# A change to a kernel

A Trainium2 kernel in raw Bass. Each change is traced through the code before it is run; then its result is given, and at the end why.

## The inputs

From the reference program:

~~~python
kernel_name = 'mk_adj_ffn_d1_adj_r2_4bbfc5'
~~~

The reference program's inputs, by name, type and shape:

~~~text
x: float32 [10000, 128]
adj: float32 [10000, 10000]
L0_gnn_item_feat: float32 [10000, 128]
L0_gnn_W_item: float32 [128, 128]
L0_gnn_b_item: float32 [128]
L0_gnn_W_user: float32 [128, 128]
L0_gnn_b_user: float32 [128]
L0_ffn_gate_w: float32 [128, 8]
L0_ffn_gate_b: float32 [8]
L0_ffn_w1: float32 [8, 128, 512]
L0_ffn_b1: float32 [8, 512]
L0_ffn_w2: float32 [8, 512, 128]
L0_ffn_b2: float32 [8, 128]
~~~

## The kernel

This version passes the check below. Parts that the changes do not touch are left out, as marked.

~~~python
from contextlib import ExitStack
import concourse.bass as bass
from concourse import mybir
ALU = mybir.AluOpType
ACT = mybir.ActivationFunctionType
AX = mybir.AxisListType
F32 = mybir.dt.float32
F32R = mybir.dt.float32r
U32 = mybir.dt.uint32
HID = 128
USERS = 10000
ITEMS = 10000
TILES = 4
TP = 125
BLOCK = TILES * TP
BLOCKS = USERS // BLOCK
FULL = ITEMS // 128
REM = ITEMS - FULL * 128
# ... lines 19 to 29 left out
EARLY = 2
assert sum(SIZES) == CHUNKS and GMAX <= 4 and BLOCKS * BLOCK == USERS
EXPERTS = 8
FF = 512
FC = FF // 128
CAP = -(-5 * USERS // (4 * EXPERTS))
SLOT_P = 98
UNIT = 4 * SLOT_P
UNITS_E = -(-CAP // UNIT)
SLOTS_E = UNITS_E * UNIT
SLOTS = EXPERTS * SLOTS_E
# ... lines 41 to 46 left out
LAG_IN, LAG_MID, LAG_Y, LAG_OUT = 1, 2, 3, 4
YRING = 4
REC = 132
C_GATE, C_RSTD, C_NB, C_TOK = 128, 129, 130, 131
# ... lines 51 to 57 left out
W2 = FC * HID + FC + 1
COLS = {}
_at = 0
for _name, _n in (("ident", 128), ("tri", TP), ("rev", TILES * EXPERTS), ("tok", 2 * TILES),
                  ("w_user", HID), ("gate_w", EXPERTS), ("gate_b", TILES * EXPERTS),
                  ("run_at", 1), ("run_no", EXPERTS), ("edge_of", EXPERTS),
                  ("starts", RUNS), ("edge_no", 1), ("edge_at", 1), ("b_user", 1),
                  ("expert_no", EXPERTS), ("unit_end", BODY)):
# ... lines 66 to 72 stand in the diff
            return ctx.enter_context(nc.sbuf_tensor(name, shape, dt))
        def sem(name):
            return ctx.enter_context(nc.semaphore(name))
        cst = sb("cst", [128, NCONST])
        def const(name, rows=128):
            a, b = COLS[name]
            return cst[0:rows, a:b]
        ident = const("ident")
# ... lines 81 to 83 left out
        h_raw = nc.alloc_sbuf_tensor_at("h_raw", [128, CHUNKS * HID], F32, offset=h_at)
        raw_at = nc.sbuf_base
        raw = sb("raw", [128, RAW, GMAX * BLOCK])
# ... lines 87 to 93 stand in the diff
        w_item, b_item = gnn[:, 0:HID], gnn[:, HID:2 * HID]
        late = sb("late", [128, 2 * TILES * REC])
        rec = late[0:TP, :].rearrange("p (q j c) -> p q j c", q=2, j=TILES)
# ... lines 97 to 100 left out
        st = sb("st", [TP, TILES, 6])
        mv = sb("mv", [TP, TILES, 2])
        ve = sb("ve", [TP, TILES])
        xst = sb("xst", [TP, TILES, 6])
        xmv = sb("xmv", [TP, TILES, 2])
        xve = sb("xve", [TP, TILES])
# ... lines 107 to 110 left out
        lg = sb("lg", [TP, TILES, EXPERTS])
# ... lines 112 to 157 left out
        def in_h_lo(at, n):
            return h_lo[:, at:at + 2 * n].rearrange("p (r n) -> p r n", r=2)
        SORT_AT = 16 * HID
# ... lines 161 to 167 left out
        order = sb("order", [1, EXPERTS], U32)
        landed_at = sb("landed_at", [1, BODY], U32)
        bank = [ctx.enter_context(nc.psum_tensor(f"bank{i}", [128, 512], F32)) for i in range(8)]
        acc = bank[0:2]
        ps_gnn, ps_x, _, ps_h0, ps_h1 = bank[2:7]
        ps_logit = bank[7][0:TP, 2 * EXPERTS:(2 + TILES) * EXPERTS].rearrange("p (j e) -> p j e", j=TILES)
        ps_count = bank[7][0:TP, 0:EXPERTS]
        ps_total = bank[7][0:TP, EXPERTS:2 * EXPERTS]
        ps_h = [ps_h0, ps_h1]
        ps_mid = [bank[0], bank[2], bank[3], bank[1]]
        ps_in, ps_y, ps_out = bank[4], bank[5], bank[6]
# ... lines 179 to 185 left out
        scattered = [sem(f"scattered{i}") for i in range(2)]
        passed_on = [sem(f"passed_on{i}") for i in range(2)]
# ... lines 188 to 200 left out
        x_var = sem("x_var")
        x_rstd = sem("x_rstd")
        x_norm = sem("x_norm")
        xl_ready = sem("xl_ready")
# ... lines 205 to 219 stand in the diff
        run_ready = sem("run_ready")
        count_done = sem("count_done")
        slots_ready = sem("slots_ready")
        dve_chain = sem("dve_chain")
# ... lines 224 to 246 left out
        class Chain:
            def __init__(self, eng, s, per):
                self.eng, self.s, self.per, self.n, self.base = eng, s, per, 0, 0
            def round(self, r):
                assert self.n in (0, self.per), (self.n, self.per)
                self.n, self.base = 0, r * self.per
            def did(self, ins):
                ins.then_inc(self.s, 1)
                self.n += 1
            def link(self, ins):
                self.did(ins)
                self.eng.wait_ge(self.s, self.base + self.n)
# ... lines 259 to 275 left out
        def has(at, lag, first=EARLY):
            return at is None or first <= at - lag < UNITS
        def is_last(b, of=1):
            return isinstance(b, int) and b >= BLOCKS - of
# ... lines 280 to 294 left out
        def _(sp):
            def load_items(g):
# ... lines 297 to 300 left out
                sp.dma_start(items[:, g % 2, 0:b - a], items_t[:, a:b]).then_inc(items_loaded[g % 2], 16)
            def body(i, q):
                b = i * 2 + q
                fixed = isinstance(b, int)
                for g in range(GROUPS):
# ... lines 306 to 315 left out
                    if last:
                        rem_b = adj_r[b] if fixed else adj_r[bass.ds(b, 1), :, :].rearrange("o p n -> (o p) n")
                        sp.dma_start(raw[0:PACK, g % RAW, n:n + BLOCK], rem_b).then_inc(raw_loaded[g % RAW], 16)
# ... lines 319 to 325 left out
            sp.dma_start(cst[:, :], consts).then_inc(consts_loaded, 16)
            sp.dma_start(gnn[:, 0:2 * HID], item_consts).then_inc(consts_loaded, 16)
# ... lines 328 to 342 left out
            def load_rec(n):
                at = expert[n // UNITS_E] * (SLOTS_E // 4) + n % UNITS_E * SLOT_P
# ... lines 345 to 347 left out
                if n < EARLY:
                    sp.wait_ge(scattered[0], ALL_OF_17)
                    sp.wait_ge(scattered[1], ALL_OF_17 - TILES * 16)
                elif n < BODY:
                    for q in range(2):
                        sp.wait_ge(scattered[q], enough[n])
                elif n == BODY:
                    for q in range(2):
                        sp.wait_ge(scattered[q], ALL_LANDED)
                sp.dma_start(recq[:, n % BODY, :, :].rearrange("p j c -> p (j c)"),
                             rec_units[bass.ds(at, SLOT_P), :]).then_inc(recq_loaded[n % BODY], 16)
            def store_last_x1():
                sp.wait_ge(x1_ready, BLOCKS)
                sp.dma_start(out[(BLOCKS - 1) * BLOCK:USERS, :].rearrange("(p j) d -> p j d", j=TILES),
                             rec[:, 1, :, 0:HID]).then_inc(stored, 16)
# ... lines 363 to 373 left out
            sp.wait_ge(passed_on[0], BLOCKS // 2 * TILES * 16)
            sp.wait_ge(passed_on[1], (BLOCKS // 2 - 1) * TILES * 16)
# ... lines 376 to 379 left out
        def _(act):
            x_rows = x.rearrange("(r j) d -> r (j d)", j=TILES)
            parts = ((0, 112), (112, TP))
# ... lines 383 to 390 stand in the diff
                m = n - HID if g == GROUPS - 1 else n
                last = nc.scalar.copy(h_hi[:, a:a + m], h_raw[:, a:a + m])
                if m < n:
                    last = nc.scalar.copy(h_hi[0:REM, a + m:a + n], h_raw[0:REM, a + m:a + n])
                last.then_inc(h_hi_ready, 1)
            def high(b, g):
                act.wait_ge(raw_loaded[g % RAW], loads(b, g))
                if not isinstance(b, int) or b > 0 or g >= HI_RING:
                    act.wait_ge(hi_used, b * GROUPS + g - HI_RING + 1)
                    act.wait_ge(lo_ready, b * GROUPS + g - HI_RING + 1)
                if g == HI_RING - 1 and (not isinstance(b, int) or b > 0):
                    act.wait_ge(lo_used, b * GROUPS)
                m, n = full_cols(g), group_cols(g)
                last = nc.scalar.copy(a_hi[:, g % HI_RING, 0:m], raw[:, g % RAW, 0:m])
                if m < n:
                    last = nc.scalar.copy(a_hi[0:PACK, g % HI_RING, m:n], raw[0:PACK, g % RAW, m:n])
                last.then_inc(hi_ready, 1)
# ... lines 408 to 442 stand in the diff
            def body(i, q):
                b = i * 2 + q
                fixed = isinstance(b, int)
                for g in range(GROUPS):
                    high(b, g)
                    if fixed and b == 0 and g + 1 < GROUPS:
# ... lines 449 to 479 stand in the diff
            blocks(act, body)
            def bias_of(k, col):
                return wb2[:, k // UNITS_E % 2, FC * HID + col:FC * HID + col + 1]
            def split_w1(i, k):
                e = i * 2 + k // UNITS_E
                act.wait_ge(weights_loaded[k // UNITS_E], (i + 1) * 32)
                if not isinstance(i, int):
                    act.wait_ge(mid_done, (e - 1) * (UNITS_E * FC))
                nc.scalar.copy(w1_hi[:, k // UNITS_E, :], wb1[:, k // UNITS_E, :]).then_inc(w1_hi_ready, 1)
            def normalize_slots(i, k):
                n = i * BODY + k
                act.wait_ge(recq_loaded[k], (i + 1) * 16)
                if not isinstance(i, int) or n >= 2:
                    act.wait_ge(x2q_turned, n - 1)
                for j in range(4):
                    last = nc.scalar.activation(x2q[:, k % 2, j, :], recq[:, k, j, 0:HID], ACT.Identity,
                                                scale=recq[:, k, j, C_RSTD:C_RSTD + 1],
                                                bias=recq[:, k, j, C_NB:C_NB + 1])
                last.then_inc(x2q_ready, 1)
            def slots_high(i, k):
                n = i * BODY + k
                act.wait_ge(x2q_turned, n + 1)
                if not isinstance(i, int) or n >= 2:
                    act.wait_ge(mid_done, (n - 1) * FC)
                nc.scalar.copy(x2q_hi[:, k % 2, :], ps_in[:, 0:UNIT]).then_inc(x2q_hi_ready, 1)
            def take_mid(i, k):
# ... lines 506 to 508 left out
                for f in range(FC):
                    act.wait_ge(mid_done, n * FC + f + 1)
                    nc.scalar.activation(hm[:, k % 2, f, :], ps_mid[f][:, 0:UNIT], ACT.Relu,
                                         bias=bias_of(k, f)).then_inc(hm_ready, 1)
            def take_y(i, k):
                n = i * BODY + k
                act.wait_ge(y_done, n + 1)
                if not isinstance(i, int) or n >= 2:
                    act.wait_ge(y_turned, n - 1)
                nc.scalar.activation(yT[:, k % 2, :], ps_y[:, 0:UNIT], ACT.Identity,
                                     bias=bias_of(k, FC)).then_inc(yT_ready, 1)
            split_w1(0, 0)
            normalize_slots(0, 0)
            normalize_slots(0, 1)
            slots_high(0, 0)
# ... lines 524 to 541 stand in the diff
                if has(at, LAG_Y):
                    take_y(i, k - LAG_Y)
            steps(act, step)
# ... lines 545 to 551 stand in the diff
            rev = const("rev", TP).rearrange("p (j e) -> p j e", j=TILES)
            gate_b = const("gate_b", TP).rearrange("p (j e) -> p j e", j=TILES)
            def each(t):
                return t[:, :].unsqueeze(2).broadcast_to([TP, TILES, EXPERTS])
            def h_bias(g):
# ... lines 557 to 559 left out
                last = v.tensor_tensor(h_raw[:, a:a + m * HID].rearrange("p (c d) -> p c d", d=HID),
                                       ps_h[g % 2][:, 0:m * HID].rearrange("p (c d) -> p c d", d=HID),
                                       b_item.unsqueeze(1).broadcast_to([128, m, HID]), ALU.add)
# ... lines 563 to 584 left out
            def variance(rows_of, stats, means, out_var, own_chain, done):
                for j in range(TILES):
                    last = v.bn_stats(stats[:, j, :], rows_of[:, j, 0:HID])
                own_chain.did(last)
                wait_on_dve(dve, own_chain.s, own_chain.base + own_chain.n)
                for j in range(TILES):
                    last = v.bn_aggr(means[:, j, :], stats[:, j, :])
                own_chain.link(last)
                v.tensor_scalar(out_var[:, :].unsqueeze(2), means[:, :, 1:2], EPS, None,
                                ALU.add).then_inc(done, 1)
            def x_variance(i, q):
# ... lines 596 to 602 stand in the diff
                    dve.wait_ge(xl_ready, b)
# ... lines 604 to 631 stand in the diff
            def pick(n):
                dve.wait_ge(shifted, n + 1)
                chain.link(v.scalar_tensor_tensor(out=wmask[:, :, :], in0=lgm[:, :, :], scalar=0.0, in1=rev,
                                                  op0=ALU.is_ge, op1=ALU.mult))
                chain.link(v.tensor_reduce(best[:, :], wmask[:, :, :], AX.X, ALU.max))
                chain.link(v.tensor_tensor(oh[:, :, :], rev, each(best), ALU.is_equal))
                chain.did(v.tensor_copy(run[:, 0, :], oh[:, 0, :]))
                chain.link(v.tensor_tensor(run[:, 1, :], oh[:, 0, :], oh[:, 1, :], ALU.add))
                chain.link(v.tensor_tensor(run[:, 2, :], run[:, 1, :], oh[:, 2, :], ALU.add))
                v.tensor_tensor(run[:, 3, :], run[:, 2, :], oh[:, 3, :], ALU.add).then_inc(run_ready, 1)
            def find_unused():
# ... lines 643 to 649 left out
                v.tensor_tensor(clear_runs[:, :], used[:, :], const("run_no", RUNS),
                                ALU.add).then_inc(clear_runs_ready, 1)
            def find_edges():
                dve.wait_ge(hi_used, (BLOCKS - 1) * GROUPS + 4)
                unused_chain.link(v.tensor_scalar(begun[:, :], const("starts", EDGE), edge[:, :], None, ALU.is_lt))
                unused_chain.link(v.tensor_reduce(runs_begun[:, :], begun[:, :], AX.X, ALU.add))
                unused_chain.did(v.tensor_scalar(edge_no[:, :], runs_begun[:, :], float(RUN), const("edge_no", EDGE),
                                                 ALU.mult, ALU.add))
                unused_chain.link(v.tensor_scalar(edge_slot[:, :], runs_begun[:, :], float(RUN),
                                                  const("edge_at", EDGE), ALU.mult, ALU.add))
                unused_chain.link(v.tensor_tensor(taken[:, :], edge[:, :], edge_no[:, :], ALU.is_gt))
                v.scalar_tensor_tensor(out=clear_edge[:, :], in0=taken[:, :], scalar=BEYOND,
                                       in1=edge_slot[:, :], op0=ALU.mult, op1=ALU.add).then_inc(clear_edge_ready, 1)
            def find_order():
                order_chain = Chain(dve, dve_order_chain, 10)
                at = [SORT_AT]
                def scratch(n):
                    at[0] += n
                    return h_raw[0:1, at[0] - n:at[0]]
                def by_expert(t):
                    return t.unsqueeze(1).broadcast_to([1, EXPERTS, EXPERTS])
                def by_place(t):
                    return t.unsqueeze(2).broadcast_to([1, EXPERTS, EXPERTS])
                key, rank, placed_e, kept = (scratch(EXPERTS) for _ in range(4))
                more, here, of_e, of_n = (scratch(EXPERTS * EXPERTS).rearrange("p (a b) -> p a b", a=EXPERTS)
                                          for _ in range(4))
                late_unit = scratch(BODY).rearrange("p (a b) -> p a b", a=2)
                number = const("expert_no", 1)
                dve.wait_ge(hi_used, (BLOCKS - 1) * GROUPS + 5)
                order_chain.round(0)
                order_chain.link(v.scalar_tensor_tensor(out=key, in0=cut[0:1, :], scalar=float(2 * EXPERTS),
                                                        in1=rev[0:1, 0, :], op0=ALU.mult, op1=ALU.add))
                order_chain.link(v.tensor_tensor(more, by_expert(key), by_place(key), ALU.is_gt))
                order_chain.link(v.tensor_reduce(rank, more, AX.X, ALU.add))
                order_chain.link(v.tensor_tensor(here, by_expert(rank), by_place(number), ALU.is_equal))
                order_chain.did(v.tensor_tensor(of_e, here, by_expert(number), ALU.mult))
                order_chain.link(v.tensor_tensor(of_n, here, by_expert(cut[0:1, :]), ALU.mult))
                order_chain.did(v.tensor_reduce(placed_e, of_e, AX.X, ALU.add))
                order_chain.link(v.tensor_reduce(kept, of_n, AX.X, ALU.add))
                order_chain.did(v.tensor_scalar(order[:, :], placed_e, 0.0, None, ALU.add))
                order_chain.link(v.tensor_tensor(late_unit,
                                                 const("unit_end", 1).rearrange("p (a b) -> p a b", a=2),
                                                 kept[:, 0:2].unsqueeze(2).broadcast_to([1, 2, UNITS_E]), ALU.is_gt))
                v.tensor_scalar(landed_at[:, :], late_unit.rearrange("p a b -> p (a b)"), float(TILES * 16),
                                float(ALL_OF_17), ALU.mult, ALU.add).then_inc(order_ready, 1)
# ... lines 695 to 701 left out
            def settle(n, q):
# ... lines 703 to 714 left out
                chain.did(v.scalar_tensor_tensor(out=kept_out[:, q, :], in0=drop[:, :], scalar=-BEYOND,
                                                 in1=tok[:, 1, :], op0=ALU.mult, op1=ALU.add))
                v.scalar_tensor_tensor(out=slot[:, q, :], in0=drop[:, :], scalar=BEYOND,
                                       in1=slotf[:, :], op0=ALU.mult, op1=ALU.add).then_inc(slots_ready, 1)
            def body(i, q):
                b = i * 2 + q
                fixed = isinstance(b, int)
                for g in range(GROUPS):
# ... lines 723 to 725 left out
                    if fixed and b == 0 and g + 2 < GROUPS:
                        h_bias(g + 2)
# ... lines 728 to 762 stand in the diff
                        x1_offset(b - 1, 1 - q)
                    if g == 17 and (not fixed or b < BLOCKS - 1):
                        x_variance(i + q, 1 - q)
                    if g == 19 and fixed and b == 0:
                        dve.wait_ge(h_product, GROUPS)
                        v.memset(rec[:, :, :, :], 0.0)
            v.memset(ones[:, :], 1.0).then_inc(set_up, 1)
            v.memset(counts[:, :], 0.0).then_inc(set_up, 1)
# ... lines 771 to 776 stand in the diff
            h_bias(1)
            x_variance(0, 0)
            blocks(dve, body)
            def split_w1(i, k):
                e = k // UNITS_E
                dve.wait_ge(w1_hi_ready, i * 2 + e + 1)
                v.tensor_tensor(w1_lo[:, e, :], wb1[:, e, :], w1_hi[:, e, :].bitcast(F32),
                                ALU.subtract).then_inc(w1_lo_ready, 1)
            def slots_low(i, k):
                dve.wait_ge(x2q_hi_ready, i * BODY + k + 1)
                v.tensor_tensor(x2q_lo[:, k % 2, :], ps_in[:, 0:UNIT], x2q_hi[:, k % 2, :].bitcast(F32),
                                ALU.subtract).then_inc(x2q_lo_ready, 1)
            def gate_and_add(i, k):
# ... lines 790 to 795 left out
                v.tensor_tensor(yf.rearrange("p (j d) -> p j d", j=4),
                                ps_out[0:SLOT_P, :].rearrange("p (j d) -> p j d", j=4),
                                recq[:, r, :, C_GATE:C_GATE + 1].broadcast_to([SLOT_P, 4, HID]),
                                ALU.mult).then_inc(y_gated, 1)
# ... lines 800 to 802 left out
                v.tensor_scalar(ymask[:, 0, :].bitcast(U32), yf, 0.0, 0.0, ALU.mult,
                                ALU.not_equal).then_inc(y_parts, 1)
                dve.wait_ge(y_parts, n * 3 + 1)
                v.tensor_tensor(ypos[:, 0, :], ypos[:, 0, :], yneg[:, 0, :], ALU.add).then_inc(y_parts, 1)
# ... lines 807 to 811 left out
                v.tensor_tensor(yout[:, u, :, :], yf.rearrange("p (j d) -> p j d", j=4), recq[:, r, :, 0:HID],
                                ALU.add).then_inc(yout_ready, 1)
# ... lines 814 to 823 stand in the diff
            def step(i, k, at):
                if has(at, 0) and k % UNITS_E == 0:
                    split_w1(i, k)
                if has(at, LAG_IN):
                    slots_low(i, k - LAG_IN)
                if has(at, LAG_OUT, 0):
# ... lines 830 to 832 left out
        def _(pool):
            p = nc.gpsimd
            def x_scale(b):
                pool.wait_ge(x_var, b + 1)
                if not isinstance(b, int) or b > 0:
                    pool.wait_ge(xl_ready, b)
# ... lines 839 to 844 stand in the diff
                wait_on_pool(pool, slots_ready, m + 1, q)
                for j in range(TILES):
                    p.indirect_dma_start(rec_d, bass.IndirectOffsetOnAxis(ap=slot[:, q, j:j + 1], axis=0),
                                         rec[:, q, j, :], None, bounds_check=SLOTS - 1,
                                         oob_is_err=False).then_inc(scattered[q], 16)
            def pass_on(q):
                for j in range(TILES):
                    p.indirect_dma_start(out, bass.IndirectOffsetOnAxis(ap=kept_out[:, q, j:j + 1], axis=0),
                                         rec[:, q, j, 0:HID], None, bounds_check=USERS - 1,
                                         oob_is_err=False).then_inc(passed_on[q], 16)
# ... lines 855 to 905 left out
        def _(pe):
# ... lines 907 to 916 left out
            def high_part(b, q, g):
# ... lines 918 to 921 left out
                elif g == 0 and (not fixed or b > 1):
                    pe.wait_ge(gnn_ready, b - 1)
# ... lines 924 to 932 left out
            def low_part(b, q, g):
                pe.wait_ge(lo_ready, b * GROUPS + g + 1)
                for c in range(min(SIZES[g], FULL - FIRST[g])):
                    k = FIRST[g] + c
                    last = nc.tensor.matmul(acc[q][:, 0:BLOCK], h_hi[:, k * HID:(k + 1) * HID],
                                            a_lo[:, g % RAW, c * BLOCK:(c + 1) * BLOCK],
                                            start=False, stop=False)
                if g == GROUPS - 1:
                    if isinstance(b, int) and b == 0:
                        pe.wait_ge(h_packed, 32)
                    c = FULL - FIRST[g]
                    last = nc.tensor.matmul(acc[q][:, 0:BLOCK], h_hi[0:PACK, FULL * HID:CHUNKS * HID],
                                            a_hi[0:PACK, g % HI_RING, c * BLOCK:(c + 1) * BLOCK],
                                            start=False, stop=True)
# ... lines 947 to 954 stand in the diff
            def users(b, q):
# ... lines 956 to 983 stand in the diff
                nc.tensor.matmul(ps_count, ones[:, :], counts[:, :], start=False, stop=True).then_inc(count_done, 1)
            def total(m):
# ... lines 986 to 988 left out
            def body(i, q):
                b = i * 2 + q
                fixed = isinstance(b, int)
                for g in range(GROUPS):
# ... lines 993 to 998 left out
                        low_part(b - 1, 1 - q, GROUPS - 1)
                    if g == 4 and (not fixed or b > 1):
# ... lines 1001 to 1026 stand in the diff
            def turn_slots(i, k):
                n = i * BODY + k
                pe.wait_ge(x2q_ready, n + 1)
                if not isinstance(i, int) or n > 0:
                    pe.wait_ge(x2q_lo_ready, n)
                for j in range(4):
                    last = nc.tensor.transpose(ps_in[:, j * SLOT_P:(j + 1) * SLOT_P], x2q[:, k % 2, j, :],
                                               ident[0:SLOT_P, 0:SLOT_P])
                last.then_inc(x2q_turned, 1)
            def mid(i, k, chunks=range(FC)):
                n, w = i * BODY + k, k // UNITS_E % 2
                pe.wait_ge(w1_lo_ready, i * 2 + k // UNITS_E + 1)
                pe.wait_ge(x2q_lo_ready, n + 1)
                for f in chunks:
                    if not isinstance(i, int) or n > 0:
                        pe.wait_ge(hm_ready, (n - 1) * FC + f + 1)
                    cols = slice(f * 128, (f + 1) * 128)
                    to = ps_mid[f][:, 0:UNIT]
                    nc.tensor.matmul(to, w1_hi[:, w, cols], x2q_hi[:, k % 2, :], start=True, stop=False)
                    nc.tensor.matmul(to, w1_lo[:, w, cols], x2q_hi[:, k % 2, :], start=False, stop=False)
                    nc.tensor.matmul(to, w1_hi[:, w, cols], x2q_lo[:, k % 2, :], start=False,
                                     stop=True).then_inc(mid_done, 1)
            def second(i, k, chunks=range(FC)):
                n, w = i * BODY + k, k // UNITS_E % 2
                pe.wait_ge(hm_ready, (n + 1) * FC)
                if not isinstance(i, int) or n > 0:
                    pe.wait_ge(yT_ready, n)
                for f in chunks:
                    last = nc.tensor.matmul(ps_y[:, 0:UNIT], wb2[:, w, f * HID:(f + 1) * HID], hm[:, k % 2, f, :],
                                            start=(f == 0), stop=(f == FC - 1))
                    if f == FC - 1:
                        last.then_inc(y_done, 1)
            def turn_y(i, k):
                n = i * BODY + k
                pe.wait_ge(yT_ready, n + 1)
                if not isinstance(i, int) or n > 0:
                    pe.wait_ge(y_gated, n)
                for j in range(4):
                    last = nc.tensor.transpose(ps_out[0:SLOT_P, j * HID:(j + 1) * HID],
                                               yT[:, k % 2, j * SLOT_P:(j + 1) * SLOT_P], ident)
# ... lines 1067 to 1088 stand in the diff
                if has(at, LAG_OUT, 0):
                    turn_y(i, k - LAG_OUT)
                if has(at, LAG_Y):
                    second(i, k - LAG_Y)
            steps(pe, step)
def kernel(x, adj, L0_gnn_item_feat, L0_gnn_W_item, L0_gnn_b_item, L0_gnn_W_user, L0_gnn_b_user,
           L0_ffn_gate_w, L0_ffn_gate_b, L0_ffn_w1, L0_ffn_b1, L0_ffn_w2, L0_ffn_b2):
    import numpy as np
    import concourse.bacc as bacc
    from concourse.bass_utils import run_bass_kernel_spmd
    adj_t = np.asarray(adj).reshape(BLOCKS, TP, TILES, ITEMS).transpose(0, 3, 2, 1)
    adj_m = np.ascontiguousarray(
        adj_t[:, :FULL * 128].reshape(BLOCKS, FULL, 128, TILES, TP).transpose(0, 2, 1, 3, 4)
    ).reshape(BLOCKS, 128, FULL * BLOCK)
    adj_r = np.tile(adj_t[:, FULL * 128:].reshape(BLOCKS, REM, BLOCK), (1, 3, 1))
    consts = np.zeros((128, NCONST), np.float32)
    def put(name, a):
        lo, hi = COLS[name]
# ... lines 1107 to 1115 left out
    put("gate_b", np.tile(np.asarray(L0_ffn_gate_b), (TP, TILES)))
    e = np.arange(EXPERTS)
    put("run_at", (np.arange(RUNS) * RUN).astype(np.float32)[:, None])
    put("run_no", (e[None, :] * (SLOTS_E // RUN) + np.arange(RUNS)[:, None]).astype(np.float32))
    r = np.arange(EDGE)
    put("edge_of", (r[:, None] // RUN == e[None, :]).astype(np.float32))
    put("starts", np.tile((np.arange(RUNS) * RUN).astype(np.float32), (EDGE, 1)))
    put("edge_no", (r % RUN - RUN).astype(np.float32)[:, None])
    put("edge_at", (r // RUN * SLOTS_E + r % RUN - RUN).astype(np.float32)[:, None])
    put("expert_no", e[None, :].astype(np.float32))
    unit_end = np.minimum((np.arange(UNITS_E) + 1) * UNIT, CAP)
    put("unit_end", np.tile(unit_end, BODY // UNITS_E)[None, :].astype(np.float32))
    put("b_user", np.asarray(L0_gnn_b_user).reshape(HID, 1))
    arrays = {
        "adj_m": adj_m,
# ... lines 1131 to 1136 stand in the diff
        "w1": np.ascontiguousarray(np.asarray(L0_ffn_w1)),
        "w2": np.concatenate([
            np.asarray(L0_ffn_w2).reshape(EXPERTS, FC, 128, HID).transpose(0, 2, 1, 3).reshape(EXPERTS, 128, FC * HID),
            np.asarray(L0_ffn_b1).reshape(EXPERTS, FC, 128).transpose(0, 2, 1),
            np.asarray(L0_ffn_b2).reshape(EXPERTS, HID, 1)], axis=2),
# ... lines 1142 to 1145 left out
    rec_d = nc.dram_tensor("records", (SLOTS, REC), F32, kind="Internal").ap()
# ... lines 1147 to 1150 left out
~~~

## The check

Each version is built for the chip and then run in the instruction-level simulator with its race detector on. The run must end, and the outputs must be finite and agree with the reference within bounds. A version can fail by a data race, a semaphore race, a deadlock, NaN or inf, wrong values, a read of memory that it has not written, or a refusal by the build. The simulator fills memory that was never written with NaN and refuses most reads of bytes that still belong to an earlier tile.

## Change 1, to the kernel above

~~~diff
--- before.py
+++ after.py
@@ -66,7 +66,7 @@
     COLS[_name] = (_at, _at + _n)
     _at += _n
 NCONST = _at
-def build(nc, adj_m, adj_r, items_t, x, consts, item_consts, w1, w2, rec_d, out):
+def build(nc, adj_m, adj_r, items_t, x, x_t, consts, item_consts, w1, w2, rec_d, out):
     ctx = ExitStack()
     with ctx:
         def sb(name, shape, dt=F32):
@@ -87,7 +87,8 @@
         a_lo = nc.alloc_sbuf_tensor_at("a_lo", [128, RAW, GMAX * BLOCK], F32R, offset=raw_at)
         a_hi = sb("a_hi", [128, HI_RING, GMAX * BLOCK], F32R)
         zeros = h_raw[:, 0:RUN * REC]
-        xb = sb("xb", [TP, 2, TILES, HID])
+        xb = sb("xb", [TP, TILES, HID])
+        xT = sb("xT", [128, BLOCK])
         rows = sb("rows", [TP, TILES, HID])
         colsT = sb("colsT", [128, BLOCK])
         gnn = sb("gnn", [128, BLOCK])
@@ -205,15 +206,17 @@
         xl_turned = sem("xl_turned")
         xlT_ready = sem("xlT_ready")
         users_done = sem("users_done")
+        xT_loaded = sem("xT_loaded")
+        gate_mean_set = sem("gate_mean_set")
+        gate_mean_done = sem("gate_mean_done")
+        gate_centred = sem("gate_centred")
         gnn_ready = sem("gnn_ready")
-        gnn_turned = sem("gnn_turned")
+        x1T_ready = sem("x1T_ready")
+        x1_turned = sem("x1_turned")
         x1_ready = sem("x1_ready")
         var_ready = sem("var_ready")
         rstd_ready = sem("rstd_ready")
         norm_ready = sem("norm_ready")
-        x2_ready = sem("x2_ready")
-        x2_turned = sem("x2_turned")
-        x2T_ready = sem("x2T_ready")
         logits_done = sem("logits_done")
         shifted = sem("shifted")
         exp_done = sem("exp_done")
@@ -383,8 +386,10 @@
             def load_x(i, q):
                 b = i * 2 + q
                 for lo, hi in parts:
-                    act.dma_start(xb[lo:hi, q, :, :].rearrange("p j d -> p (j d)"),
+                    act.dma_start(xb[lo:hi, :, :].rearrange("p j d -> p (j d)"),
                                   x_rows[bass.ds(b * TP + lo, hi - lo), :]).then_inc(x_loaded[q], 16)
+            def load_xT(b):
+                act.dma_start(xT[:, :], x_t[bass.ds(b, 1), :, :].rearrange("o p n -> (o p) n")).then_inc(xT_loaded, 16)
             def h_high(g):
                 act.wait_ge(h_biased, g + 1)
                 a, n = FIRST[g] * HID, SIZES[g] * HID
@@ -408,35 +413,31 @@
             def take_gnn(n, q):
                 act.wait_ge(lo_used, (n + 1) * GROUPS)
                 if not isinstance(n, int) or n > 0:
-                    act.wait_ge(gnn_turned, n)
-                nc.scalar.activation(gnn[:, 0:BLOCK], acc[q][:, 0:BLOCK], ACT.Identity,
+                    act.wait_ge(logits_done, n)
+                    act.wait_ge(x1_turned, n)
+                nc.scalar.activation(gnn[:, 0:BLOCK], acc[q][:, 0:BLOCK], ACT.Relu,
                                      bias=const("b_user")).then_inc(gnn_ready, 1)
-            def normalize_x(b, q):
+            def take_x1(n, q, pairs):
+                act.wait_ge(x1_turned, n + 1)
+                if not isinstance(n, int) or n > 1:
+                    act.wait_ge(scattered[q], pairs * (TILES * 16))
+                    act.wait_ge(passed_on[q], pairs * (TILES * 16))
+                turned = ps_out if is_last(n) else ps_gnn
+                nc.scalar.copy(rec[:, q, :, 0:HID],
+                               turned[0:TP, :].rearrange("p (j d) -> p j d", j=TILES)).then_inc(x1_ready, 1)
+            def normalize_x(b):
                 act.wait_ge(x_norm, b + 1)
-                if not isinstance(b, int) or b > 1:
-                    act.wait_ge(x2_turned, b if is_last(b) else b - 1)
+                if not isinstance(b, int) or b > 0:
+                    act.wait_ge(xl_turned, b)
                 for j in range(TILES):
-                    last = nc.scalar.activation(rows[:, j, :], xb[:, q, j, :], ACT.Identity,
+                    last = nc.scalar.activation(rows[:, j, :], xb[:, j, :], ACT.Identity,
                                                 scale=xrs[:, j:j + 1], bias=xnb[:, j:j + 1])
                 last.then_inc(xl_ready, 1)
             def take_xl(b):
                 act.wait_ge(xl_turned, b + 1)
-                if not isinstance(b, int) or b > 1:
-                    act.wait_ge(logits_done, b if is_last(b) else b - 1)
+                if not isinstance(b, int) or b > 0:
+                    act.wait_ge(users_done, b)
                 nc.scalar.copy(colsT[:, :], ps_x[:, 0:BLOCK]).then_inc(xlT_ready, 1)
-            def normalize_x1(n, q):
-                act.wait_ge(norm_ready, n + 1)
-                act.wait_ge(xl_turned, n + 1 if is_last(n, 2) else n + 2)
-                for j in range(TILES):
-                    last = nc.scalar.activation(rows[:, j, :], rec[:, q, j, 0:HID], ACT.Identity,
-                                                scale=rec[:, q, j, C_RSTD:C_RSTD + 1],
-                                                bias=rec[:, q, j, C_NB:C_NB + 1])
-                last.then_inc(x2_ready, 1)
-            def take_x2(n):
-                act.wait_ge(x2_turned, n + 1)
-                act.wait_ge(users_done, n + 1 if is_last(n, 2) else n + 2)
-                turned = ps_out if is_last(n) else ps_x
-                nc.scalar.copy(colsT[:, :], turned[:, 0:BLOCK]).then_inc(x2T_ready, 1)
             def exps(m):
                 act.wait_ge(shifted, m + 1)
                 nc.scalar.activation(ex[:, :, :], lgm[:, :, :], ACT.Exp).then_inc(exp_done, 1)
@@ -449,31 +450,25 @@
                         h_high(g + 1)
                     if g == 4 and (not fixed or b > 0):
                         take_gnn(b - 1, 1 - q)
-                    if g == 6 and not is_last(b):
-                        normalize_x(b, q)
+                    if g == 6:
+                        normalize_x(b)
                     if g == 7 and (not fixed or b > 1):
                         exps(b - 2)
-                    if g == 11 and not is_last(b):
+                    if g == 8 and not is_last(b):
+                        act.wait_ge(xl_ready, b + 1)
+                        load_x(i + q, 1 - q)
+                    if g == 6 and is_last(b):
+                        take_x1(b - 1, 0, i + q - 1)
+                    if g == 10 and (not fixed or 0 < b < BLOCKS - 1):
+                        take_x1(b - 1, 1 - q, i + q - 1)
+                    if g == 11 and is_last(b):
+                        exps(b - 1)
+                    if g == 11:
                         take_xl(b)
-                    if fixed and b == 0 and g == 12:
-                        load_x(0, 1)
-                    if g == 13 and (not fixed or 0 < b < BLOCKS - 1):
-                        act.wait_ge(x1_ready, b)
-                        load_x(i + q, 1 - q)
-                    if g == 15 and (not fixed or 0 < b < BLOCKS - 1):
-                        normalize_x1(b - 1, 1 - q)
-                    if g == 19 and (not fixed or 0 < b < BLOCKS - 1):
-                        take_x2(b - 1)
-                    if is_last(b):
-                        if g == 10:
-                            normalize_x1(b - 1, 0)
-                        if g == 12:
-                            take_x2(b - 1)
-                            normalize_x(b, 1)
-                        if g == 14:
-                            take_xl(b)
-                        if g == 16:
-                            exps(b - 1)
+                    if g == 13:
+                        if not fixed or b > 0:
+                            act.wait_ge(x1T_ready, b)
+                        load_xT(b)
             load_x(0, 0)
             act.wait_ge(consts_loaded, 32)
             h_high(0)
@@ -524,18 +519,18 @@
             slots_high(0, 1)
             take_gnn(BLOCKS - 1, 1)
             take_mid(0, 0)
+            take_x1(BLOCKS - 1, 1, BLOCKS // 2 - 1)
             take_mid(0, 1)
-            normalize_x1(BLOCKS - 1, 1)
             take_y(0, 0)
-            take_x2(BLOCKS - 1)
             exps(BLOCKS - 1)
+            normalize_slots(0, 2)
             take_y(0, 1)
             def step(i, k, at):
                 if has(at, 0) and k % UNITS_E == 0:
                     split_w1(i, k)
                 if has(at, LAG_IN):
                     slots_high(i, k - LAG_IN)
-                if has(at, 0):
+                if has(at, 0, EARLY + 1):
                     normalize_slots(i, k)
                 if has(at, LAG_MID):
                     take_mid(i, k - LAG_MID)
@@ -545,7 +540,7 @@
         @block.vector
         def _(dve):
             v = nc.vector
-            chain = Chain(dve, dve_chain, 21)
+            chain = Chain(dve, dve_chain, 22)
             x_chain = Chain(dve, x_chain_done, 2)
             x1_chain = Chain(dve, x1_chain_done, 2)
             unused_chain = Chain(dve, dve_unused_chain, 9)
@@ -596,7 +591,7 @@
                 b = i * 2 + q
                 x_chain.round(b)
                 dve.wait_ge(x_loaded[q], (i + 1) * 32)
-                variance(xb[:, q, :, :], xst, xmv, xve, x_chain, x_var)
+                variance(xb[:, :, :], xst, xmv, xve, x_chain, x_var)
             def x_offset(b):
                 dve.wait_ge(x_rstd, b + 1)
                 if not isinstance(b, int) or b > 0:
@@ -604,28 +599,27 @@
                 v.scalar_tensor_tensor(out=xnb[:, :].unsqueeze(2), in0=xmv[:, :, 0:1], scalar=-1.0,
                                        in1=xrs[:, :].unsqueeze(2), op0=ALU.mult,
                                        op1=ALU.mult).then_inc(x_norm, 1)
-            def add_x(n, q, pairs):
-                dve.wait_ge(gnn_turned, n + 1)
-                if not isinstance(n, int) or n > 1:
-                    dve.wait_ge(scattered[q], pairs * (TILES * 16))
-                    dve.wait_ge(passed_on[q], pairs * (TILES * 16))
-                v.scalar_tensor_tensor(out=rec[:, q, :, 0:HID],
-                                       in0=(ps_out if is_last(n) else ps_gnn)[0:TP, :].rearrange("p (j d) -> p j d", j=TILES),
-                                       scalar=0.0,
-                                       in1=xb[:, q, :, :], op0=ALU.max, op1=ALU.add).then_inc(x1_ready, 1)
-            def x1_variance(n, q):
+            def add_x(n):
+                dve.wait_ge(gnn_ready, n + 1)
+                dve.wait_ge(xT_loaded, (n + 1) * 16)
+                v.tensor_tensor(gnn[:, :], gnn[:, :], xT[:, :], ALU.add).then_inc(x1T_ready, 1)
+            def x1_variance(n):
                 x1_chain.round(n)
-                dve.wait_ge(x1_ready, n + 1)
-                variance(rec[:, q, :, :], st, mv, ve, x1_chain, var_ready)
+                dve.wait_ge(x1_turned, n + 1)
+                turned = ps_out if is_last(n) else ps_gnn
+                variance(turned[0:TP, :].rearrange("p (j d) -> p j d", j=TILES), st, mv, ve, x1_chain, var_ready)
             def x1_offset(n, q):
                 dve.wait_ge(rstd_ready, n + 1)
                 v.scalar_tensor_tensor(out=rec[:, q, :, C_NB:C_NB + 1], in0=mv[:, :, 0:1], scalar=-1.0,
                                        in1=rec[:, q, :, C_RSTD:C_RSTD + 1], op0=ALU.mult,
                                        op1=ALU.mult).then_inc(norm_ready, 1)
-            def choose(n):
+            def choose(n, q):
                 chain.round(n)
                 dve.wait_ge(logits_done, n + 1)
-                chain.link(v.tensor_tensor(lg[:, :, :], ps_logit, gate_b, ALU.add))
+                dve.wait_ge(rstd_ready, n + 1)
+                chain.link(v.tensor_tensor(lg[:, :, :], ps_logit, rec[:, q, :, C_RSTD:C_RSTD + 1].broadcast_to(
+                    [TP, TILES, EXPERTS]), ALU.mult))
+                chain.link(v.tensor_tensor(lg[:, :, :], lg[:, :, :], gate_b, ALU.add))
                 chain.did(v.tensor_scalar(tok[:, :, :], tok[:, :, :], float(BLOCK), None, ALU.add))
                 chain.link(v.tensor_reduce(mx[:, :], lg[:, :, :], AX.X, ALU.max))
                 v.tensor_tensor(lgm[:, :, :], lg[:, :, :], each(mx), ALU.subtract).then_inc(shifted, 1)
@@ -728,35 +722,33 @@
                     if g == 1:
                         x_offset(b)
                     if g == 2 and (not fixed or b > 1):
-                        choose(b - 2)
+                        choose(b - 2, q)
                     if g == 3 and (not fixed or b > 1):
                         pick(b - 2)
                     if is_last(b):
-                        if g == 5:
-                            add_x(b - 1, 0, i + q - 1)
+                        if g == 4:
+                            add_x(b - 1)
                         if g == 6:
-                            x1_variance(b - 1, 0)
-                        if g == 8:
+                            x1_variance(b - 1)
+                            find_edges()
+                        if g == 9:
                             x1_offset(b - 1, 0)
-                        if g == 9:
-                            find_edges()
+                            choose(b - 1, 0)
                         if g == 10:
-                            find_order()
-                        if g == 13:
-                            choose(b - 1)
-                        if g == 14:
                             pick(b - 1)
-                        if g == 16:
+                        if g == 12:
                             assign(b - 1, 0)
                             settle(b - 1, 0)
+                        if g == 14:
+                            find_order()
                     if g == 7 and (not fixed or b > 1):
                         assign(b - 2, q)
                     if g == 8 and (not fixed or b > 1):
                         settle(b - 2, q)
+                    if g == 5 and (not fixed or 0 < b < BLOCKS - 1):
+                        add_x(b - 1)
                     if g == 10 and (not fixed or 0 < b < BLOCKS - 1):
-                        add_x(b - 1, 1 - q, i + q - 1)
-                    if g == 11 and (not fixed or 0 < b < BLOCKS - 1):
-                        x1_variance(b - 1, 1 - q)
+                        x1_variance(b - 1)
                     if g == 12 and fixed and b == BLOCKS - 2:
                         find_unused()
                     if g == 13 and (not fixed or 0 < b < BLOCKS - 1):
@@ -771,6 +763,9 @@
             v.memset(neghalf[:, :], -0.5).then_inc(set_up, 1)
             dve.wait_ge(consts_loaded, 32)
             v.tensor_copy(tok[:, :, :].rearrange("p a j -> p (a j)"), const("tok", TP)).then_inc(set_up, 1)
+            v.memset(colsT[:, 0:HID], 1.0 / HID).then_inc(gate_mean_set, 1)
+            dve.wait_ge(gate_mean_done, 1)
+            v.tensor_tensor(const("gate_w"), const("gate_w"), ps_x[:, 0:EXPERTS], ALU.subtract).then_inc(gate_centred, 1)
             dve.wait_ge(set_up, 4)
             h_bias(0)
             h_low(0)
@@ -814,10 +809,10 @@
             split_w1(0, 0)
             slots_low(0, 0)
             slots_low(0, 1)
-            add_x(BLOCKS - 1, 1, BLOCKS // 2 - 1)
-            x1_variance(BLOCKS - 1, 1)
+            add_x(BLOCKS - 1)
+            x1_variance(BLOCKS - 1)
             x1_offset(BLOCKS - 1, 1)
-            choose(BLOCKS - 1)
+            choose(BLOCKS - 1, 1)
             pick(BLOCKS - 1)
             assign(BLOCKS - 1, 1)
             settle(BLOCKS - 1, 1)
@@ -839,6 +834,7 @@
                 p.tensor_tensor(xrs[:, :], xve[:, :], neghalf[:, :], ALU.pow).then_inc(x_rstd, 1)
             def x1_scale(n, q):
                 pool.wait_ge(var_ready, n + 1)
+                pool.wait_ge(x1_ready, n + 1)
                 p.tensor_tensor(rec[:, q, :, C_RSTD:C_RSTD + 1], ve[:, :].unsqueeze(2),
                                 neghalf[:, :].unsqueeze(2), ALU.pow).then_inc(rstd_ready, 1)
             def scatter(m, q):
@@ -947,8 +943,8 @@
                 last.then_inc(lo_used, 1)
             def turn_x(b):
                 pe.wait_ge(xl_ready, b + 1)
-                if not isinstance(b, int) or b > 1:
-                    pe.wait_ge(x2T_ready, b if is_last(b) else b - 1)
+                if not isinstance(b, int) or b > 0:
+                    pe.wait_ge(xlT_ready, b)
                 for j in range(TILES):
                     last = nc.tensor.transpose(ps_x[:, j * TP:(j + 1) * TP], rows[:, j, :], ident[0:TP, 0:TP])
                 last.then_inc(xl_turned, 1)
@@ -956,28 +952,23 @@
                 pe.wait_ge(xlT_ready, b + 1)
                 nc.tensor.matmul(acc[q][:, 0:BLOCK], const("w_user"), colsT[:, :], start=False,
                                  stop=False).then_inc(users_done, 1)
-            def turn_gnn(n):
-                pe.wait_ge(gnn_ready, n + 1)
+            def logits(n):
+                pe.wait_ge(x1T_ready, n + 1)
                 if not isinstance(n, int) or n > 0:
+                    pe.wait_ge(shifted, n)
+                for j in range(TILES):
+                    last = nc.tensor.matmul(ps_logit[:, j, :], gnn[:, j * TP:(j + 1) * TP], const("gate_w"),
+                                            start=True, stop=True)
+                last.then_inc(logits_done, 1)
+            def turn_x1(n):
+                if not isinstance(n, int) or n > 0:
+                    pe.wait_ge(var_ready, n)
                     pe.wait_ge(x1_ready, n)
                 turned = ps_out if is_last(n) else ps_gnn
                 for j in range(TILES):
                     last = nc.tensor.transpose(turned[0:TP, j * HID:(j + 1) * HID], gnn[:, j * TP:(j + 1) * TP],
                                                ident)
-                last.then_inc(gnn_turned, 1)
-            def turn_x2(n):
-                pe.wait_ge(x2_ready, n + 1)
-                pe.wait_ge(xlT_ready, n + 1 if is_last(n, 2) else n + 2)
-                turned = ps_out if is_last(n) else ps_x
-                for j in range(TILES):
-                    last = nc.tensor.transpose(turned[:, j * TP:(j + 1) * TP], rows[:, j, :], ident[0:TP, 0:TP])
-                last.then_inc(x2_turned, 1)
-            def logits(n):
-                pe.wait_ge(x2T_ready, n + 1)
-                for j in range(TILES):
-                    last = nc.tensor.matmul(ps_logit[:, j, :], colsT[:, j * TP:(j + 1) * TP], const("gate_w"),
-                                            start=True, stop=True)
-                last.then_inc(logits_done, 1)
+                last.then_inc(x1_turned, 1)
             def count(m):
                 pe.wait_ge(run_ready, m + 1)
                 nc.tensor.matmul(ps_count, const("tri", TP), run[:, 3, :], start=True, stop=False)
@@ -1001,26 +992,15 @@
                         if fixed and b == BLOCKS - 2:
                             total(b - 2)
                         count(b - 2)
-                    if g == 6 and (not fixed or 0 < b < BLOCKS - 1):
-                        turn_gnn(b - 1)
-                    if g == 8 and not is_last(b):
+                    if g == (2 if is_last(b) else 5) and (not fixed or b > 0):
+                        logits(b - 1)
+                        turn_x1(b - 1)
+                    if g == 8:
                         turn_x(b)
                     if g == 14:
                         users(b, q)
-                    if g == 17 and (not fixed or 0 < b < BLOCKS - 1):
-                        turn_x2(b - 1)
-                    if g == 19 and (not fixed or 0 < b < BLOCKS - 1):
-                        logits(b - 1)
                     if is_last(b):
-                        if g == 1:
-                            turn_gnn(b - 1)
-                        if g == 8:
-                            turn_x2(b - 1)
                         if g == 9:
-                            logits(b - 1)
-                        if g == 10:
-                            turn_x(b)
-                        if g == 13:
                             count(b - 1)
                         if g >= GROUPS - EARLY:
                             turn_slots(0, g - GROUPS + EARLY)
@@ -1067,22 +1047,25 @@
                 last.then_inc(y_turned, 1)
             pe.wait_ge(consts_loaded, 32)
             pe.wait_ge(set_up, 4)
+            pe.wait_ge(gate_mean_set, 1)
+            nc.tensor.matmul(ps_x[:, 0:EXPERTS], colsT[:, 0:HID], const("gate_w"), start=True,
+                             stop=True).then_inc(gate_mean_done, 1)
+            pe.wait_ge(gate_centred, 1)
             h_chunks(0)
             h_chunks(1)
             blocks(pe, body)
             low_part(BLOCKS - 1, 1, GROUPS - 1)
-            mid(0, 0, range(0, 2))
-            turn_gnn(BLOCKS - 1)
-            mid(0, 0, range(2, FC))
+            mid(0, 0)
+            logits(BLOCKS - 1)
+            turn_x1(BLOCKS - 1)
             mid(0, 1)
             second(0, 0)
-            turn_x2(BLOCKS - 1)
             second(0, 1, range(0, 2))
-            logits(BLOCKS - 1)
+            count(BLOCKS - 1)
+            turn_slots(0, 2)
             second(0, 1, range(2, FC))
-            count(BLOCKS - 1)
             def step(i, k, at):
-                if has(at, LAG_IN):
+                if has(at, LAG_IN, EARLY + 1):
                     turn_slots(i, k - LAG_IN)
                 if has(at, LAG_MID):
                     mid(i, k - LAG_MID)
@@ -1131,6 +1114,8 @@
         "adj_r": adj_r,
         "items_t": np.ascontiguousarray(np.asarray(L0_gnn_item_feat).T),
         "x": np.ascontiguousarray(np.asarray(x)),
+        "x_t": np.ascontiguousarray(np.asarray(x).reshape(BLOCKS, TP, TILES, HID).transpose(0, 3, 2, 1)
+                                    ).reshape(BLOCKS, HID, BLOCK),
         "consts": consts,
         "item_consts": np.concatenate([np.asarray(L0_gnn_W_item).T, np.tile(np.asarray(L0_gnn_b_item), (128, 1))],
                                       axis=1),
~~~

### Trace

1. Hunks in diff order.
   - `build` gains `x_t`.
   - `xb` loses its q axis; `xT` [128, 500] is new.
   - Semaphores: `xT_loaded`, `gate_mean_set`, `gate_mean_done`, `gate_centred`, `x1T_ready`, `x1_turned` are added; `gnn_turned`, `x2_ready`, `x2_turned`, `x2T_ready` are removed.
   - ACT: `load_x` uses the single `xb`, `load_xT` is new, `take_gnn` applies Relu, `take_x1` copies `ps_gnn`/`ps_out` into `rec`, `normalize_x1` and `take_x2` are gone, and the schedule and tail move.
   - DVE: chain length 21 to 22, `add_x` works in place on `gnn`, `x1_variance` reads PSUM, `choose` multiplies by rstd, the schedule moves, and `gate_w` is centred at start.
   - Pool: `x1_scale` also waits `x1_ready`.
   - PE: `logits` reads `gnn`, `turn_x1` replaces `turn_gnn`, `turn_x2` is gone, block schedule moves, a gate-mean matmul is added, and the tail runs `mid(0, 0)` whole.
   - Host: array `x_t`.

2. Is `xb` overwritten too early? ACT at g 8 does `act.wait_ge(xl_ready, b + 1)` and then `load_x(i + q, 1 - q)`. `xl_ready` b+1 follows `normalize_x(b)`, which waited `x_norm`, after the bn_stats reads. For b=0 the load goes to `x_loaded[1]` and is awaited at 32; for b=1 to `x_loaded[0]`, awaited at 64. Block 19 loads nothing. Closed.

3. Is `xT` safe? `load_xT(0)` has no earlier reader. `load_xT(b)` waits `x1T_ready` b, which is `add_x(b-1)` complete, and that waited `xT_loaded` b*16. One DMA is in flight at a time. For b=19 the value 19 comes from `add_x(18)` at DVE g 4, and `add_x(19)` needs 320 from 20 loads. Columns: the host's transpose (0,3,2,1) gives column j*125+p, the order used in `adj_t`. Closed.

4. Gate arithmetic. Matmul of a 1/128-filled `colsT[:, 0:HID]` with `gate_w` puts the column mean on all 128 rows, and DVE subtracts it. `choose` forms rstd * (x1 . W'), which equals normalised x1 times W. DVE sets all four `set_up` increments before waiting `gate_mean_done`; PE waits `set_up` 4 and then `gate_mean_set`. No cycle. `ps_x` is next written by `turn_x(0)`, after `gate_centred`. The extra `chain.link` explains 22. The in-place operation on `lg` comes after a link. Closed.

5. `gnn` lifetime. `take_gnn(n)` waits `logits_done` n and `x1_turned` n; `add_x(n)` waits `gnn_ready` n+1; `logits(n)` waits `x1T_ready` n+1, and `turn_x1(n)` follows it on PE. Every reader of the previous contents is awaited. Closed.

6. `rows`, `colsT`, `ps_x`. `normalize_x(b)` waits `xl_turned` b, `take_xl(b)` waits `users_done` b, `turn_x(b)` waits `xlT_ready` b. The single buffers are covered.

7. Deadlock in the last block? PE at g 2 waits for DVE g 4 (`add_x(18)`), which needs ACT g 4 (`take_gnn(18)`). The older version already made PE at g 1 wait for that ACT g 4. Some of the ring waits and the value of `HI_RING` are left out, so only plausibility can be stated. `take_x1(18)` at ACT g 6 precedes Pool's rstd and DVE `choose(18, 0)` at g 9. No cycle appears in the printed lines.

8. Who orders ACT and DVE on the turned bank? `take_x1(n)`: `act.wait_ge(x1_turned, n + 1)` and then a copy reading `ps_gnn` rows 0-124. `x1_variance(n)`: `dve.wait_ge(x1_turned, n + 1)` and then `bn_stats` on the same bank 2. Both are at g 10 for middle blocks, and for n=19 both read bank 6. Neither waits for the other: `x1_ready` is awaited by Pool, PE and SP, `var_ready` by Pool and PE. The Trainium skill's PSUM page says that two engines on one bank and quadrant collide, reads against reads included. This is a bank conflict on the chip; two reads may or may not be reported by a race detector.

9. Bank 7. `logits(b-1)` now runs at PE g 5, after `count(b-2)` at g 4. It waits `x1T_ready`, set by DVE at g 5, and `shifted` b-1. DVE runs `assign(b-2, q)` at g 7, after `count_done`; its body is left out, but the counts live in `ps_count`/`ps_total`, the same bank 7 as `ps_logit`. No printed wait keeps the logits write away from a DVE read of the counts. Before, logits ran at g 19. The bytes differ, so this is again a bank conflict and not an overlap.

10. The tail on PE. Banks: `acc = bank[0:2]`, `ps_mid = [bank[0], bank[2], bank[3], bank[1]]`, so f=3 of `mid` writes bank 1, which is `acc[1]`. Block 19 has q=1 and accumulates in `acc[1]`. Its reader is ACT `take_gnn(BLOCKS - 1, 1)`, which waits `lo_used` 20*GROUPS, the increment of `low_part(BLOCKS - 1, 1, GROUPS - 1)`. The next PE work is `mid(0, 0)`.

11. Does `mid(0, 0)` wait for that ACT read? Its waits are `w1_lo_ready` 1 and `x2q_lo_ready` 1; `hm_ready` is skipped, since n=0. `x2q_lo_ready` 1 derives from `slots_high(0, 0)` on ACT, which stands before `take_gnn(BLOCKS - 1, 1)`. `w1_lo_ready` 1 derives from `split_w1(0, 0)`, also earlier on ACT. Neither covers `take_gnn`. The old code ran chunks 0 and 1, then `turn_gnn` with `pe.wait_ge(gnn_ready, n + 1)` = 20, and only then chunks 2 and 3. The new code reaches `gnn_ready` only indirectly, in `logits(BLOCKS - 1)`, after all four chunks. The `start=True` matmul of f=3 into columns 0-391 of bank 1 is therefore unordered with the ACT read of columns 0-499 of the same bank. Same bytes, one write and one read, two engines.

12. Other banks of `mid(0, 0)`. Bank 0 was read by `take_gnn(18, 0)`, and bank 2 by `take_x1(18)` on ACT and `x1_variance(18)` on DVE, all before the slot work that `x2q_lo_ready` 1 covers. Bank 3 was read by `take_xl(19)`, awaited through `xlT_ready` by `users`. Bank 6: `turn_y` for unit 0 follows `count(BLOCKS - 1)`, which needs `run_ready` 20, after the DVE variance, and `yT_ready` 1 follows `take_x1(19)` on ACT. These are ordered.

13. Weighing. Numerics, the single buffers and counts hold. The strongest fault is step 11: an unordered PE write to `acc[1]` against the ACT read of the last block, present on every schedule as a missing order even if timing lets the read win. Steps 8 and 9 add unordered accesses to one PSUM bank by two engines, from block 1 and block 2 on. All are of one kind, so the forecast is a data race.

Verdict before the run: it fails with a data race (chance of passing: 7 in 100).

### Result

The version failed with a data race.

~~~text
PsumBankConflict: PSUM bank conflict (core 0): DVE READ(bank2) and the earlier Activation READ(bank2) both use PSUM bank 2, partitions 0-31, and nothing orders them: the earlier instruction is Activation instruction #71 and engine DVE is only synchronized with Activation instructions through #70.
Prior Instruction I-1375 : ACT TensorCopy wait:S[x1_turned]>=1 out=[dt.float32@late_set:[[1056, 125], [132, 4], [1, 128]]] in=[dt.float32@bank2_set:[[512, 125], [1, 512]]]  update:S[x1_ready]++1
Current Instruction I-2894 : DVE BNStats wait:S[x1_turned]>=1 out=[dt.float32@st_set:[[24, 125], [1, 6]]] in=[dt.float32@bank2_set:[[512, 125], [1, 128]]] 
~~~

## Trying a fix

Step 8 found it: ACT I-1375, `take_x1(0)`, and DVE I-2894, the `bn_stats` of `x1_variance(0)`, share bank 2 after `x1_turned`. `x1_ready` supplies the missing order. Steps 9 and 11 name the same slip: `count` moves behind `logits`, and f=3 of `mid(0, 0)` waits for `gnn_ready`.

~~~diff
--- before.py
+++ after.py
@@ -606,5 +606,5 @@
             def x1_variance(n):
                 x1_chain.round(n)
-                dve.wait_ge(x1_turned, n + 1)
+                dve.wait_ge(x1_ready, n + 1)
                 turned = ps_out if is_last(n) else ps_gnn
                 variance(turned[0:TP, :].rearrange("p (j d) -> p j d", j=TILES), st, mv, ve, x1_chain, var_ready)
@@ -989,5 +989,5 @@
                     elif not fixed or b > 0:
                         low_part(b - 1, 1 - q, GROUPS - 1)
-                    if g == 4 and (not fixed or b > 1):
+                    if g == 6 and (not fixed or b > 1):
                         if fixed and b == BLOCKS - 2:
                             total(b - 2)
@@ -1056,5 +1056,7 @@
             blocks(pe, body)
             low_part(BLOCKS - 1, 1, GROUPS - 1)
-            mid(0, 0)
+            mid(0, 0, range(0, FC - 1))
+            pe.wait_ge(gnn_ready, BLOCKS)
+            mid(0, 0, range(FC - 1, FC))
             logits(BLOCKS - 1)
             turn_x1(BLOCKS - 1)
~~~

`x1_ready` n+1 follows the ACT copy, which itself waited `x1_turned`. With `count(b - 2)` at PE g 6, `count_done` puts the DVE reads of bank 7 after `logits(b - 1)`, and DVE `assign` at g 7 still finds its count. `take_gnn(19)` needs nothing from the last chunk, so the new wait closes no cycle. The left-out ring waits and the body of `total` are the main risk, beside a further fault hidden until now. Chance of passing: 66 in 100.

The patched version passed the check.

The run confirms a clean pass for the three edits together; no hunk was tested alone, and the patched version was not run on a chip. The patch cures the reported fault. It gives up overlap of the ACT copy with the DVE variance, and of the last `mid(0, 0)` chunk with `take_gnn(19)`. PSUM variance and the new logits path stay. Moving `count` assumes that the left-out body of `assign` reads bank 7 after `count_done`.

## Why change 1 failed

The deciding rule is on the Trainium skill's PSUM page: two engines on one bank and quadrant need an order, reads included. Before the change only DVE `add_x` read what `turn_gnn` wrote, and the variance read `rec` after `x1_ready`.

A chip would be harmed too if the reads overlap, which their common release makes likely (not run): the page measured ScalarE-read with VectorE-read raising `PSUM_COLLISION` on 20 of 20 executes, colliding readers mostly getting wrong data.

The trace in hindsight. Step 8 decided it. The result settles its doubt, "two reads may or may not be reported": they are reported. Step 13 puts step 11 first, but the check stopped at step 8's pair, which is equally unordered on every schedule and is met at n=0, in block 1, while step 11 lies in the tail.

Step 11's race follows from the printed code but was not reported; the patched version orders it by waiting `gnn_ready` before chunk 3. Step 9 rested on the left-out body of `assign` and was not reported either; the patched version puts `count` behind `logits`, and its pass does not show whether that was needed. Step 7 rested on left-out ring waits. The first result did not settle it; the patched version ran to the end with PE's g 2 wait unchanged.

To carry over. When a change lets a second engine access a PSUM bank and quadrant that another engine already uses, check that semaphore waits, direct or through other engines, order the two accesses; a shared wait on the producer orders neither against the other, and the bank rule covers reads against reads and different bytes of the bank.
